# A change to a kernel

A Trainium2 kernel in Tile. Each change is traced through the code before it is run; then its result is given, and at the end why.

## The inputs

The reference program's inputs, by name, type and shape:

~~~text
L0_attn_x: float32 [2, 4096, 256]
L0_attn_time_mix_k: float32 [256]
L0_attn_time_mix_v: float32 [256]
L0_attn_time_mix_r: float32 [256]
L0_attn_W_k: float32 [256, 256]
L0_attn_W_v: float32 [256, 256]
L0_attn_W_r: float32 [256, 256]
L0_attn_W_o: float32 [256, 256]
L0_attn_time_decay: float32 [256]
L0_attn_time_first: float32 [256]
L0_ffn_w1_w: float32 [1024, 256]
L0_ffn_w1_s: float32 [1024]
L0_ffn_w2_w: float32 [1024, 256]
L0_ffn_w2_s: float32 [1024]
L0_ffn_h1_w: float32 [1024, 1024]
L0_ffn_h1_s: float32 [1024]
L0_ffn_h2_w: float32 [1024, 1024]
L0_ffn_h2_s: float32 [1024]
L0_ffn_w3_w: float32 [256, 1024]
L0_ffn_w3_s: float32 [256]
~~~

## The kernel

This version passes the check below.

~~~python
from contextlib import ExitStack
import concourse.bass as bass
import concourse.tile as tile
from concourse import mybir
from concourse._compat import with_exitstack
F32 = mybir.dt.float32
F32R = mybir.dt.float32r
AF = mybir.ActivationFunctionType
ALU = mybir.AluOpType
P = 128
B, T, D, HID = 2, 4096, 256, 1024
TS = 512
ND = D // P
NH = HID // P
NT = T // TS
PIECE = 512
LN_EPS = 1e-5
NEG_CLAMP = -30.0
WKV_EPS = 1e-9
LOG_ZERO = -3.0e38
MK, MV, MR, DECAY, FIRST, S3 = (ND * n for n in range(6))
S1, S2, SH1, SH2 = (6 * ND + NH * n for n in range(4))
NVEC = 6 * ND + 4 * NH
@with_exitstack
def tile_rwkv_block(
    ctx: ExitStack,
    tc: tile.TileContext,
    x: bass.AP,
    vecs: bass.AP,
    w_attn: bass.AP,
    w1: bass.AP,
    w2: bass.AP,
    h1: bass.AP,
    h2: bass.AP,
    w3: bass.AP,
    out: bass.AP,
):
    nc = tc.nc
    flags = ctx.enter_context(tc.tile_pool(name="flags", bufs=1))
    with ExitStack() as inner:
        inexact = split_block(inner, tc, flags, x, vecs, w_attn, w1, w2, h1, h2, w3, out)
    count = nc.values_load(inexact, min_val=0, max_val=1)
    with tc.If(count > 0):
        with ExitStack() as inner:
            general_block(inner, tc, x, vecs, w_attn, w1, w2, h1, h2, w3, out)
def split_block(ctx, tc, flags, x, vecs, w_attn, w1, w2, h1, h2, w3, out):
    nc = tc.nc
    tensor, vector, scalar = nc.tensor, nc.vector, nc.scalar
    const = ctx.enter_context(tc.tile_pool(name="const", bufs=1))
    xpool = ctx.enter_context(tc.tile_pool(name="x", bufs=3))
    wide = ctx.enter_context(tc.tile_pool(name="wide", bufs=4))
    one = ctx.enter_context(tc.tile_pool(name="one", bufs=1))
    tmp = ctx.enter_context(tc.tile_pool(name="tmp", bufs=3))
    hid = ctx.enter_context(tc.tile_pool(name="hid", bufs=16))
    stream = ctx.enter_context(tc.tile_pool(name="stream", bufs=3))
    dram = ctx.enter_context(tc.tile_pool(name="dram", bufs=1, space=bass.MemoryType.DRAM))
    ps_attn = ctx.enter_context(tc.tile_pool(name="ps_attn", bufs=3, space=bass.MemoryType.PSUM))
    ps_ffn = ctx.enter_context(tc.tile_pool(name="ps_ffn", bufs=5, space=bass.MemoryType.PSUM))
    tiles = [(b, n) for b in range(B) for n in range(NT)]
    def hbm(t, b, n):
        return t[b, :, n * TS : (n + 1) * TS].rearrange("(h p) t -> p h t", p=P)
    def load_x(i):
        x_sb = xpool.tile([P, ND, TS], F32, tag="x", name="x_sb")
        nc.sync.dma_start(out=x_sb, in_=hbm(x, *tiles[i]))
        return x_sb
    loaded = {0: load_x(0)}
    vec = const.tile([P, NVEC], F32, name="vec")
    nc.sync.dma_start(out=vec, in_=vecs)
    wa_sb = const.tile([P, 4, ND, D], F32, name="wa_sb")
    nc.sync.dma_start(out=wa_sb, in_=w_attn)
    w1_sb = const.tile([P, ND, HID], F32R, name="w1_sb")
    w2_sb = const.tile([P, ND, HID], F32R, name="w2_sb")
    h1_sb = const.tile([P, NH, HID], F32R, name="h1_sb")
    w3_sb = const.tile([P, NH, D], F32R, name="w3_sb")
    h2_hbm = dram.tile([NH, P, NH, P], F32R, name="h2_hbm")
    for sb, src in ((w1_sb, w1), (w2_sb, w2), (h1_sb, h1)):
        nc.gpsimd.dma_start(out=sb, in_=src)
    for f in range(NH):
        nc.gpsimd.dma_start(out=h2_hbm[f], in_=h2[:, :, f * P : (f + 1) * P])
    nc.gpsimd.dma_start(out=w3_sb, in_=w3)
    mean_w = const.tile([P, P], F32, name="mean_w")
    vector.memset(mean_w, 1.0 / D)
    mean_wr = const.tile([P, P], F32R, name="mean_wr")
    scalar.activation(mean_wr, mean_w, AF.Copy)
    eps = const.tile([P, 1], F32, name="eps")
    vector.memset(eps, LN_EPS)
    unmix = const.tile([P, 3 * ND], F32, name="unmix")
    vector.tensor_scalar(unmix, vec[:, 0 : 3 * ND], -1.0, 1.0, ALU.mult, ALU.add)
    prev = const.tile([P, ND, 1], F32, name="prev")
    log_max = const.tile([P, ND], F32, name="log_max")
    numer = const.tile([P, ND], F32, name="numer")
    pieces = []
    for sb, src in ((w1_sb, w1), (w2_sb, w2), (h1_sb, h1), (w3_sb, w3)):
        n = src.shape[1] * src.shape[2] // PIECE
        sb, src = (t.rearrange("p a b -> p (a b)") for t in (sb, src))
        pieces += [(sb[:, k * PIECE : (k + 1) * PIECE], src[:, k * PIECE : (k + 1) * PIECE]) for k in range(n)]
    rounded = const.tile([P, len(pieces) + NH * (NH * P // PIECE)], F32, name="rounded")
    found = iter(range(rounded.shape[1]))
    def compare(kept, given, shape):
        raw = tmp.tile(shape, F32, tag="full", name="raw")
        nc.sync.dma_start(out=raw, in_=given)
        j = next(found)
        vector.scalar_tensor_tensor(
            raw, raw, 1.0, kept.bitcast(F32), ALU.mult, ALU.not_equal, accum_out=rounded[:, j : j + 1]
        )
    def col(base, j):
        return vec[:, base + j : base + j + 1]
    def product(psum, weights, src):
        n = len(src)
        for c in range(n):
            tensor.matmul(psum, weights(c), src[c], start=c == 0, stop=c == n - 1)
    def split_product(psum, weights, src):
        n = len(src)
        for c in range(n):
            hi, lo = src[c]
            tensor.matmul(psum, weights(c), hi, start=c == 0, stop=False)
            tensor.matmul(psum, weights(c), lo, start=False, stop=c == n - 1)
    def split(hi, lo, full):
        scalar.activation(hi, full, AF.Copy)
        vector.tensor_tensor(lo, full, hi.bitcast(F32), ALU.subtract)
    def average(psum, both, busy):
        if busy:
            parts = one.tile([P, 2, TS], F32R, tag="sc", name="parts")
            split(parts[:, 0, :], parts[:, 1, :], both)
            split_product(psum, lambda c: mean_wr, [(parts[:, 0, :], parts[:, 1, :])])
        else:
            tensor.matmul(psum, mean_w, both, start=True, stop=True)
    def layernorm(src, xc, busy):
        both = one.tile([P, TS], F32, tag="both", name="both")
        vector.tensor_tensor(both, src[:, 0, :], src[:, 1, :], ALU.add)
        mean = ps_attn.tile([P, TS], F32, tag="pa", name="mean")
        average(mean, both, busy)
        for h in range(ND):
            vector.tensor_tensor(xc[:, h, :], src[:, h, :], mean, ALU.subtract)
        yield
        sq = wide.tile([P, ND, TS], F32, tag="wide", name="sq")
        scalar.activation(sq, xc, AF.Square)
        vector.tensor_tensor(sq[:, 0, :], sq[:, 0, :], sq[:, 1, :], ALU.add)
        var = ps_attn.tile([P, TS], F32, tag="pa", name="var")
        average(var, sq[:, 0, :], busy)
        rstd = one.tile([P, TS], F32, tag="both", name="rstd")
        scalar.activation(rstd, var, AF.Sqrt, bias=eps)
        yield
        vector.reciprocal(rstd, rstd)
        for h in range(ND):
            vector.tensor_tensor(xc[:, h, :], xc[:, h, :], rstd, ALU.mult)
        yield
    def wkv(h, k, v, r, y, first):
        w, u = col(DECAY, h), col(FIRST, h)
        lm = one.tile([P, TS + 1], F32, tag="lm", name="lm")
        num = one.tile([P, TS + 1], F32, tag="num", name="num")
        if first:
            vector.memset(lm[:, 0:1], LOG_ZERO)
            vector.memset(num[:, 0:1], 0.0)
        else:
            vector.tensor_copy(lm[:, 0:1], log_max[:, h : h + 1])
            vector.tensor_copy(num[:, 0:1], numer[:, h : h + 1])
        vector.tensor_tensor_scan(
            lm[:, 1:], w.to_broadcast([P, TS]), k, lm[:, 0:1], ALU.add, ALU.max
        )
        vector.tensor_copy(log_max[:, h : h + 1], lm[:, TS:])
        old = lm[:, :TS]
        sc = one.tile([P, 2, TS], F32, tag="sc", name="sc")
        vector.scalar_tensor_tensor(sc[:, 1, :], old, w, k, ALU.add, ALU.subtract)
        vector.tensor_scalar(sc[:, 0, :], sc[:, 1, :], NEG_CLAMP, 0.0, ALU.max, ALU.min)
        vector.tensor_scalar(sc[:, 1, :], sc[:, 1, :], 0.0, -NEG_CLAMP, ALU.max, ALU.min)
        scalar.activation(sc[:, 0, :], sc[:, 0, :], AF.Exp)
        scalar.activation(sc[:, 1, :], sc[:, 1, :], AF.Exp, scale=-1.0)
        so = one.tile([P, 2, TS], F32, tag="so", name="so")
        vector.scalar_tensor_tensor(so[:, 1, :], k, u, old, ALU.add, ALU.subtract)
        vector.tensor_scalar(so[:, 1, :], so[:, 1, :], NEG_CLAMP, -NEG_CLAMP, ALU.max, ALU.min)
        scalar.activation(so[:, 0, :], so[:, 1, :], AF.Sigmoid, scale=-1.0)
        scalar.activation(so[:, 1, :], so[:, 1, :], AF.Sigmoid)
        yield
        vector.tensor_tensor(sc[:, 1, :], sc[:, 1, :], v, ALU.mult)
        vector.tensor_tensor_scan(
            num[:, 1:], sc[:, 0, :], sc[:, 1, :], num[:, 0:1], ALU.mult, ALU.add
        )
        vector.tensor_copy(numer[:, h : h + 1], num[:, TS:])
        yield
        vector.tensor_tensor(so[:, 0, :], so[:, 0, :], num[:, :TS], ALU.mult)
        vector.tensor_tensor(so[:, 1, :], so[:, 1, :], v, ALU.mult)
        yield
        vector.tensor_tensor(so[:, 0, :], so[:, 0, :], so[:, 1, :], ALU.add)
        vector.tensor_tensor(y[:, h, :], so[:, 0, :], r, ALU.mult)
        yield
    def attention(i, got):
        first = tiles[i][1] == 0
        x_sb = loaded.pop(i)
        if i + 1 < len(tiles):
            loaded[i + 1] = load_x(i + 1)
        xn = one.tile([P, ND, TS + 1], F32, tag="xn", name="xn")
        if first:
            vector.memset(xn[:, :, 0:1], 0.0)
        else:
            vector.tensor_copy(xn[:, :, 0:1], prev)
        yield from layernorm(x_sb, xn[:, :, 1:], i > 0)
        vector.tensor_copy(prev, xn[:, :, TS:])
        mixed = []
        for m in range(3):
            mx = wide.tile([P, ND, TS], F32, tag="wide", name="mx")
            for h in range(ND):
                j = m * ND + h
                vector.tensor_scalar(mx[:, h, :], xn[:, h, :TS], unmix[:, j : j + 1], None, ALU.mult)
                vector.scalar_tensor_tensor(
                    mx[:, h, :], xn[:, h, 1:], vec[:, j : j + 1], mx[:, h, :], ALU.mult, ALU.add
                )
            mixed.append([mx[:, h, :] for h in range(ND)])
            yield
        yield
        y = wide.tile([P, ND, TS], F32, tag="wide", name="y")
        for h in range(ND):
            kvr = []
            for m, name in enumerate("kvr"):
                ps = ps_attn.tile([P, TS], F32, tag="pa", name="ps_" + name)
                product(ps, lambda c, m=m: wa_sb[:, m, c, h * P : (h + 1) * P], mixed[m])
                sb = one.tile([P, TS], F32, tag=name, name=name)
                scalar.activation(sb, ps, AF.Sigmoid if name == "r" else AF.Copy)
                kvr.append(sb)
            yield
            yield from wkv(h, *kvr, y, first)
        for h in range(ND):
            ps = ps_attn.tile([P, TS], F32, tag="pa", name="ps_o")
            product(
                ps,
                lambda c: wa_sb[:, 3, c, h * P : (h + 1) * P],
                [y[:, c, :] for c in range(ND)],
            )
            vector.tensor_tensor(x_sb[:, h, :], x_sb[:, h, :], ps, ALU.add)
        yield
        x2 = wide.tile([P, ND, TS], F32, tag="wide", name="x2")
        yield from layernorm(x_sb, x2, i > 0)
        x2_hi = one.tile([P, ND, TS], F32R, tag="x2_hi", name="x2_hi")
        x2_lo = one.tile([P, ND, TS], F32R, tag="x2_lo", name="x2_lo")
        split(x2_hi, x2_lo, x2)
        got[i] = (x_sb, [(x2_hi[:, c, :], x2_lo[:, c, :]) for c in range(ND)])
    def hidden():
        return (
            hid.tile([P, TS], F32R, tag="hi", name="hi"),
            hid.tile([P, TS], F32R, tag="lo", name="lo"),
        )
    def ffn(i, x1, x2):
        if i > 0:
            for kept, given in pieces[2 * (i - 1) : 2 * i]:
                compare(kept, given, [P, PIECE])
        ha = []
        for f in range(NH):
            fs = slice(f * P, (f + 1) * P)
            pa = ps_ffn.tile([P, TS], F32, tag="pf", name="pa")
            split_product(pa, lambda c: w1_sb[:, c, fs], x2)
            pb = ps_ffn.tile([P, TS], F32, tag="pf", name="pb")
            split_product(pb, lambda c: w2_sb[:, c, fs], x2)
            full = tmp.tile([P, TS], F32, tag="full", name="gated")
            scalar.activation(full, pa, AF.Silu, scale=col(S1, f))
            vector.scalar_tensor_tensor(full, pb, col(S2, f), full, ALU.mult, ALU.mult)
            hi, lo = hidden()
            split(hi, lo, full)
            ha.append((hi, lo))
            yield
        for layer, scales in enumerate((SH1, SH2)):
            src, ha = ha, []
            for f in range(NH):
                fs = slice(f * P, (f + 1) * P)
                if layer == 1:
                    block = stream.tile([P, NH, P], F32R, tag="h2", name="h2_sb")
                    nc.sync.dma_start(out=block.bitcast(F32), in_=h2_hbm[f].bitcast(F32))
                ps = ps_ffn.tile([P, TS], F32, tag="pf", name="ph")
                split_product(ps, lambda c: block[:, c, :] if layer else h1_sb[:, c, fs], src)
                hi, lo = hidden()
                scalar.activation(hi, ps, AF.Gelu, scale=col(scales, f))
                full = tmp.tile([P, TS], F32, tag="full", name="full")
                scalar.activation(full, ps, AF.Gelu, scale=col(scales, f))
                vector.tensor_tensor(lo, full, hi.bitcast(F32), ALU.subtract)
                ha.append((hi, lo))
                if layer == 1 and i == f + 1:
                    n = PIECE // P
                    for c in range(0, NH, n):
                        compare(block[:, c : c + n, :], h2[:, c : c + n, fs], [P, n, P])
                yield
        for h in range(ND):
            ps = ps_ffn.tile([P, TS], F32, tag="pf", name="po")
            split_product(ps, lambda c: w3_sb[:, c, h * P : (h + 1) * P], ha)
            vector.scalar_tensor_tensor(
                x1[:, h, :], ps, col(S3, h), x1[:, h, :], ALU.mult, ALU.add
            )
            yield
        nc.sync.dma_start(out=hbm(out, *tiles[i]), in_=x1)
    got = {}
    for _ in attention(0, got):
        pass
    for i in range(len(tiles)):
        ahead = attention(i + 1, got) if i + 1 < len(tiles) else iter(())
        for _ in ffn(i, *got.pop(i)):
            next(ahead, None)
        for _ in ahead:
            pass
        if i == NH:
            assert len(pieces) <= 2 * (len(tiles) - 1)
    total = flags.tile([P, 1], F32, name="total")
    vector.tensor_reduce(total, rounded, mybir.AxisListType.X, ALU.add)
    everywhere = ps_attn.tile([P, 1], F32, tag="pa", name="everywhere")
    tensor.matmul(everywhere, mean_w, total, start=True, stop=True)
    inexact = flags.tile([P, 1], mybir.dt.int32, name="inexact")
    vector.tensor_scalar(inexact, everywhere, 0.0, None, ALU.is_gt)
    return inexact[0:1, 0:1]
def general_block(
    ctx: ExitStack,
    tc: tile.TileContext,
    x: bass.AP,
    vecs: bass.AP,
    w_attn: bass.AP,
    w1: bass.AP,
    w2: bass.AP,
    h1: bass.AP,
    h2: bass.AP,
    w3: bass.AP,
    out: bass.AP,
):
    nc = tc.nc
    tensor, vector, scalar = nc.tensor, nc.vector, nc.scalar
    const = ctx.enter_context(tc.tile_pool(name="const", bufs=1))
    xpool = ctx.enter_context(tc.tile_pool(name="x", bufs=2))
    wide = ctx.enter_context(tc.tile_pool(name="wide", bufs=4))
    one = ctx.enter_context(tc.tile_pool(name="one", bufs=1))
    two = ctx.enter_context(tc.tile_pool(name="two", bufs=2))
    hid = ctx.enter_context(tc.tile_pool(name="hid", bufs=2))
    ps_attn = ctx.enter_context(tc.tile_pool(name="ps_attn", bufs=3, space=bass.MemoryType.PSUM))
    ps_ffn = ctx.enter_context(tc.tile_pool(name="ps_ffn", bufs=5, space=bass.MemoryType.PSUM))
    tiles = [(b, n) for b in range(B) for n in range(NT)]
    def hbm(t, b, n):
        return t[b, :, n * TS : (n + 1) * TS].rearrange("(h p) t -> p h t", p=P)
    def load_x(i):
        x_sb = xpool.tile([P, ND, TS], F32, tag="x", name="x_sb")
        nc.sync.dma_start(out=x_sb, in_=hbm(x, *tiles[i]))
        return x_sb
    loaded = {0: load_x(0)}
    vec = const.tile([P, NVEC], F32, name="vec")
    nc.sync.dma_start(out=vec, in_=vecs)
    wa_sb = const.tile([P, 4, ND, D], F32, name="wa_sb")
    nc.sync.dma_start(out=wa_sb, in_=w_attn)
    w1_sb = const.tile([P, ND, HID], F32, name="w1_sb")
    w2_sb = const.tile([P, ND, HID], F32, name="w2_sb")
    h1_sb = const.tile([P, NH, HID], F32, name="h1_sb")
    h2_sb = const.tile([P, NH, HID], F32, name="h2_sb")
    w3_sb = const.tile([P, NH, D], F32, name="w3_sb")
    for sb, src in ((w1_sb, w1), (w2_sb, w2), (h1_sb, h1), (h2_sb, h2), (w3_sb, w3)):
        nc.sync.dma_start(out=sb, in_=src)
    mean_w = const.tile([P, P], F32, name="mean_w")
    vector.memset(mean_w, 1.0 / D)
    eps = const.tile([P, 1], F32, name="eps")
    vector.memset(eps, LN_EPS)
    unmix = const.tile([P, 3 * ND], F32, name="unmix")
    vector.tensor_scalar(unmix, vec[:, 0 : 3 * ND], -1.0, 1.0, ALU.mult, ALU.add)
    prev = const.tile([P, ND, 1], F32, name="prev")
    log_max = const.tile([P, ND], F32, name="log_max")
    numer = const.tile([P, ND], F32, name="numer")
    def col(base, j):
        return vec[:, base + j : base + j + 1]
    def product(psum, weights, src):
        n = len(src)
        for c in range(n):
            tensor.matmul(psum, weights(c), src[c], start=c == 0, stop=c == n - 1)
    def layernorm(src, dst, xc):
        mean = ps_attn.tile([P, TS], F32, tag="pa", name="mean")
        product(mean, lambda c: mean_w, [src[:, h, :] for h in range(ND)])
        for h in range(ND):
            vector.tensor_tensor(xc[:, h, :], src[:, h, :], mean, ALU.subtract)
        yield
        sq = wide.tile([P, ND, TS], F32, tag="wide", name="sq")
        scalar.activation(sq, xc, AF.Square)
        var = ps_attn.tile([P, TS], F32, tag="pa", name="var")
        product(var, lambda c: mean_w, [sq[:, h, :] for h in range(ND)])
        rstd = one.tile([P, TS], F32, tag="rstd", name="rstd")
        scalar.activation(rstd, var, AF.Sqrt, bias=eps)
        yield
        vector.reciprocal(rstd, rstd)
        for h in range(ND):
            vector.tensor_tensor(dst[:, h, :], xc[:, h, :], rstd, ALU.mult)
        yield
    def wkv(h, k, v, r, y, first):
        w, u = col(DECAY, h), col(FIRST, h)
        lm = one.tile([P, TS + 1], F32, tag="lm", name="lm")
        num = one.tile([P, TS + 1], F32, tag="num", name="num")
        if first:
            vector.memset(lm[:, 0:1], LOG_ZERO)
            vector.memset(num[:, 0:1], 0.0)
        else:
            vector.tensor_copy(lm[:, 0:1], log_max[:, h : h + 1])
            vector.tensor_copy(num[:, 0:1], numer[:, h : h + 1])
        vector.tensor_tensor_scan(
            lm[:, 1:], w.to_broadcast([P, TS]), k, lm[:, 0:1], ALU.add, ALU.max
        )
        vector.tensor_copy(log_max[:, h : h + 1], lm[:, TS:])
        old, new = lm[:, :TS], lm[:, 1:]
        sc = two.tile([P, 2, TS], F32, tag="sc", name="sc")
        vector.scalar_tensor_tensor(sc[:, 0, :], old, w, new, ALU.add, ALU.subtract)
        vector.tensor_tensor(sc[:, 1, :], k, new, ALU.subtract)
        vector.tensor_scalar(sc, sc, NEG_CLAMP, None, ALU.max)
        scalar.activation(sc, sc, AF.Exp)
        peak = one.tile([P, TS], F32, tag="peak", name="peak")
        vector.scalar_tensor_tensor(peak, k, u, old, ALU.add, ALU.max)
        so = two.tile([P, 2, TS], F32, tag="sc", name="so")
        vector.tensor_tensor(so[:, 0, :], old, peak, ALU.subtract)
        vector.scalar_tensor_tensor(so[:, 1, :], k, u, peak, ALU.add, ALU.subtract)
        vector.tensor_scalar(so, so, NEG_CLAMP, None, ALU.max)
        scalar.activation(so, so, AF.Exp)
        yield
        vector.tensor_tensor(sc[:, 1, :], sc[:, 1, :], v, ALU.mult)
        vector.tensor_tensor_scan(
            num[:, 1:], sc[:, 0, :], sc[:, 1, :], num[:, 0:1], ALU.mult, ALU.add
        )
        vector.tensor_copy(numer[:, h : h + 1], num[:, TS:])
        den = one.tile([P, TS], F32, tag="den", name="den")
        vector.tensor_tensor(den, so[:, 0, :], so[:, 1, :], ALU.add)
        vector.tensor_scalar(den, den, WKV_EPS, None, ALU.add)
        yield
        vector.reciprocal(den, den)
        vector.tensor_tensor(so[:, 0, :], so[:, 0, :], num[:, :TS], ALU.mult)
        vector.tensor_tensor(so[:, 1, :], so[:, 1, :], v, ALU.mult)
        yield
        vector.tensor_tensor(so[:, 0, :], so[:, 0, :], so[:, 1, :], ALU.add)
        vector.tensor_tensor(so[:, 0, :], so[:, 0, :], den, ALU.mult)
        vector.tensor_tensor(y[:, h, :], so[:, 0, :], r, ALU.mult)
        yield
    def attention(i, got):
        first = tiles[i][1] == 0
        x_sb = loaded.pop(i)
        if i + 1 < len(tiles):
            loaded[i + 1] = load_x(i + 1)
        xn = one.tile([P, ND, TS + 1], F32, tag="xn", name="xn")
        if first:
            vector.memset(xn[:, :, 0:1], 0.0)
        else:
            vector.tensor_copy(xn[:, :, 0:1], prev)
        xc = wide.tile([P, ND, TS], F32, tag="wide", name="xc")
        yield from layernorm(x_sb, xn[:, :, 1:], xc)
        vector.tensor_copy(prev, xn[:, :, TS:])
        mixed = []
        for m in range(3):
            mx = wide.tile([P, ND, TS], F32, tag="wide", name="mx")
            for h in range(ND):
                j = m * ND + h
                part = one.tile([P, TS], F32, tag="part", name="part")
                vector.tensor_scalar(part, xn[:, h, :TS], unmix[:, j : j + 1], None, ALU.mult)
                vector.scalar_tensor_tensor(
                    mx[:, h, :], xn[:, h, 1:], vec[:, j : j + 1], part, ALU.mult, ALU.add
                )
            mixed.append([mx[:, h, :] for h in range(ND)])
            yield
        y = wide.tile([P, ND, TS], F32, tag="wide", name="y")
        for h in range(ND):
            kvr = []
            for m, name in enumerate("kvr"):
                ps = ps_attn.tile([P, TS], F32, tag="pa", name="ps_" + name)
                product(ps, lambda c, m=m: wa_sb[:, m, c, h * P : (h + 1) * P], mixed[m])
                sb = one.tile([P, TS], F32, tag=name, name=name)
                scalar.activation(sb, ps, AF.Sigmoid if name == "r" else AF.Copy)
                kvr.append(sb)
            yield
            yield from wkv(h, *kvr, y, first)
        x1 = two.tile([P, ND, TS], F32, tag="x1", name="x1")
        for h in range(ND):
            ps = ps_attn.tile([P, TS], F32, tag="pa", name="ps_o")
            product(
                ps,
                lambda c: wa_sb[:, 3, c, h * P : (h + 1) * P],
                [y[:, c, :] for c in range(ND)],
            )
            vector.tensor_tensor(x1[:, h, :], x_sb[:, h, :], ps, ALU.add)
        yield
        x2 = one.tile([P, ND, TS], F32, tag="x2", name="x2")
        yield from layernorm(x1, x2, x2)
        got[i] = (x1, x2)
    def ffn(i, x1, x2):
        src = [x2[:, c, :] for c in range(ND)]
        ha = hid.tile([P, NH, TS], F32, tag="hid", name="ha")
        for f in range(NH):
            fs = slice(f * P, (f + 1) * P)
            pa = ps_ffn.tile([P, TS], F32, tag="pf", name="pa")
            product(pa, lambda c: w1_sb[:, c, fs], src)
            pb = ps_ffn.tile([P, TS], F32, tag="pf", name="pb")
            product(pb, lambda c: w2_sb[:, c, fs], src)
            gate = two.tile([P, TS], F32, tag="gate", name="gate")
            scalar.activation(gate, pa, AF.Silu, scale=col(S1, f))
            vector.scalar_tensor_tensor(ha[:, f, :], pb, col(S2, f), gate, ALU.mult, ALU.mult)
            yield
        for weights, scales in ((h1_sb, SH1), (h2_sb, SH2)):
            src = [ha[:, c, :] for c in range(NH)]
            ha = hid.tile([P, NH, TS], F32, tag="hid", name="ha")
            for f in range(NH):
                ps = ps_ffn.tile([P, TS], F32, tag="pf", name="ph")
                product(ps, lambda c: weights[:, c, f * P : (f + 1) * P], src)
                scalar.activation(ha[:, f, :], ps, AF.Gelu, scale=col(scales, f))
                yield
        src = [ha[:, c, :] for c in range(NH)]
        for h in range(ND):
            ps = ps_ffn.tile([P, TS], F32, tag="pf", name="po")
            product(ps, lambda c: w3_sb[:, c, h * P : (h + 1) * P], src)
            vector.scalar_tensor_tensor(
                x1[:, h, :], ps, col(S3, h), x1[:, h, :], ALU.mult, ALU.add
            )
            yield
        nc.sync.dma_start(out=hbm(out, *tiles[i]), in_=x1)
    got = {}
    for _ in attention(0, got):
        pass
    for i in range(len(tiles)):
        ahead = attention(i + 1, got) if i + 1 < len(tiles) else iter(())
        for _ in ffn(i, *got.pop(i)):
            next(ahead, None)
        for _ in ahead:
            pass
def kernel(**inputs):
    import numpy as _np
    import concourse.bacc as _bacc
    import concourse.tile as _tile
    from concourse.bass_utils import run_bass_kernel_spmd as _run
    given = {k: _np.asarray(v) for k, v in inputs.items()}
    def vector(name):
        return given[name].reshape(-1, P).T
    def weights(name):
        w = given[name]
        return w.T.reshape(-1, P, w.shape[0]).transpose(1, 0, 2)
    arrays = {
        "x": given["L0_attn_x"].transpose(0, 2, 1),
        "vecs": _np.concatenate(
            [vector("L0_attn_time_" + n) for n in ("mix_k", "mix_v", "mix_r", "decay", "first")]
            + [vector(f"L0_ffn_{n}_s") for n in ("w3", "w1", "w2", "h1", "h2")],
            axis=1,
        ),
        "w_attn": _np.stack([weights("L0_attn_W_" + n) for n in "kvro"], axis=1),
    }
    for n in ("w1", "w2", "h1", "h2", "w3"):
        arrays[n] = weights(f"L0_ffn_{n}_w")
    arrays = {f"in_{n}": _np.ascontiguousarray(a) for n, a in arrays.items()}
    nc = _bacc.Bacc("TRN2", target_bir_lowering=False, num_devices=1)
    args = [nc.dram_tensor(n, a.shape, F32, kind="ExternalInput").ap() for n, a in arrays.items()]
    args.append(nc.dram_tensor("out", (B, D, T), F32, kind="ExternalOutput").ap())
    with _tile.TileContext(nc) as tc:
        tile_rwkv_block(tc, *args)
    r = _run(nc, [arrays], core_ids=[0])
    return _np.ascontiguousarray(_np.asarray(r.results[0]["out"]).transpose(0, 2, 1))
~~~

## The check

Each version is built for the chip and then run in the instruction-level simulator with its race detector on. The run must end, and the outputs must be finite and agree with the reference within bounds. A version can fail by a data race, a semaphore race, a deadlock, NaN or inf, wrong values, a read of memory that it has not written, or a refusal by the build. The simulator fills memory that was never written with NaN and refuses most reads of bytes that still belong to an earlier tile. Tile gives a tile its slot at its first write; tiles of one tag take their slots in the order in which the code first writes them, while other ready work may be reordered; a deadlock over slots is found when the kernel is built.

## Change 1, to the kernel above

~~~diff
--- before.py
+++ after.py
@@ -55,19 +55,31 @@
     stream = ctx.enter_context(tc.tile_pool(name="stream", bufs=3))
     dram = ctx.enter_context(tc.tile_pool(name="dram", bufs=1, space=bass.MemoryType.DRAM))
     ps_attn = ctx.enter_context(tc.tile_pool(name="ps_attn", bufs=3, space=bass.MemoryType.PSUM))
-    ps_ffn = ctx.enter_context(tc.tile_pool(name="ps_ffn", bufs=5, space=bass.MemoryType.PSUM))
+    ps_sum = ctx.enter_context(tc.tile_pool(name="ps_sum", bufs=1, space=bass.MemoryType.PSUM))
+    ps_ffn = ctx.enter_context(tc.tile_pool(name="ps_ffn", bufs=4, space=bass.MemoryType.PSUM))
     tiles = [(b, n) for b in range(B) for n in range(NT)]
     def hbm(t, b, n):
         return t[b, :, n * TS : (n + 1) * TS].rearrange("(h p) t -> p h t", p=P)
-    def load_x(i):
+    whole = slice(0, TS)
+    halves = [slice(k * TS // 2, (k + 1) * TS // 2) for k in range(2)]
+    def load_x(i, pieces=((nc.gpsimd, whole),)):
         x_sb = xpool.tile([P, ND, TS], F32, tag="x", name="x_sb")
-        nc.sync.dma_start(out=x_sb, in_=hbm(x, *tiles[i]))
+        for queue, p in pieces:
+            queue.dma_start(out=x_sb[:, :, p], in_=hbm(x, *tiles[i])[:, :, p])
         return x_sb
-    loaded = {0: load_x(0)}
+    ident = hid.tile([P, P], F32, tag="hi", name="ident")
+    nc.gpsimd.memset(ident, 0.0)
+    nc.gpsimd.affine_select(
+        out=ident, in_=ident, compare_op=ALU.not_equal, fill=1.0, base=0, pattern=[[-1, P]], channel_multiplier=1
+    )
+    loaded = {0: load_x(0, list(zip((nc.sync, nc.scalar), halves)))}
     vec = const.tile([P, NVEC], F32, name="vec")
     nc.sync.dma_start(out=vec, in_=vecs)
     wa_sb = const.tile([P, 4, ND, D], F32, name="wa_sb")
-    nc.sync.dma_start(out=wa_sb, in_=w_attn)
+    nc.scalar.dma_start(out=wa_sb[:, 0], in_=w_attn[:, 0])
+    loaded[1] = load_x(1, [(nc.sync, whole)])
+    for m in range(1, 4):
+        nc.sync.dma_start(out=wa_sb[:, m], in_=w_attn[:, m])
     w1_sb = const.tile([P, ND, HID], F32R, name="w1_sb")
     w2_sb = const.tile([P, ND, HID], F32R, name="w2_sb")
     h1_sb = const.tile([P, NH, HID], F32R, name="h1_sb")
@@ -81,9 +93,20 @@
     mean_w = const.tile([P, P], F32, name="mean_w")
     vector.memset(mean_w, 1.0 / D)
     mean_wr = const.tile([P, P], F32R, name="mean_wr")
-    scalar.activation(mean_wr, mean_w, AF.Copy)
+    vector.tensor_copy(mean_wr, mean_w)
     eps = const.tile([P, 1], F32, name="eps")
     vector.memset(eps, LN_EPS)
+    root = const.tile([P, 1], F32, name="root")
+    def load_sqrt_table():
+        return scalar.activation(root, eps, AF.Sqrt)
+    load_sqrt_table()
+    unread = ps_attn.tile([P, TS], F32, tag="pa", name="unread")
+    def keep_warm(n):
+        for _ in range(n):
+            tensor.matmul(
+                unread.rearrange("p (a b) -> p a b", b=P), mean_wr, mean_wr.unsqueeze(1).to_broadcast([P, TS // P, P]),
+                start=True, stop=True,
+            )
     unmix = const.tile([P, 3 * ND], F32, name="unmix")
     vector.tensor_scalar(unmix, vec[:, 0 : 3 * ND], -1.0, 1.0, ALU.mult, ALU.add)
     prev = const.tile([P, ND, 1], F32, name="prev")
@@ -98,7 +121,7 @@
     found = iter(range(rounded.shape[1]))
     def compare(kept, given, shape):
         raw = tmp.tile(shape, F32, tag="full", name="raw")
-        nc.sync.dma_start(out=raw, in_=given)
+        nc.gpsimd.dma_start(out=raw, in_=given)
         j = next(found)
         vector.scalar_tensor_tensor(
             raw, raw, 1.0, kept.bitcast(F32), ALU.mult, ALU.not_equal, accum_out=rounded[:, j : j + 1]
@@ -115,134 +138,246 @@
             hi, lo = src[c]
             tensor.matmul(psum, weights(c), hi, start=c == 0, stop=False)
             tensor.matmul(psum, weights(c), lo, start=False, stop=c == n - 1)
+    marks = {}
     def split(hi, lo, full):
         scalar.activation(hi, full, AF.Copy)
-        vector.tensor_tensor(lo, full, hi.bitcast(F32), ALU.subtract)
-    def average(psum, both, busy):
-        if busy:
-            parts = one.tile([P, 2, TS], F32R, tag="sc", name="parts")
-            split(parts[:, 0, :], parts[:, 1, :], both)
-            split_product(psum, lambda c: mean_wr, [(parts[:, 0, :], parts[:, 1, :])])
-        else:
-            tensor.matmul(psum, mean_w, both, start=True, stop=True)
-    def layernorm(src, xc, busy):
-        both = one.tile([P, TS], F32, tag="both", name="both")
+        marks["split"] = vector.tensor_tensor(lo, full, hi.bitcast(F32), ALU.subtract)
+    def average(psum, both):
+        pieces = one.tile([P, 2, TS], F32R, tag="sums", name="sums")
+        split(pieces[:, 0, :], pieces[:, 1, :], both)
+        split_product(psum, lambda c: mean_wr, [(pieces[:, 0, :], pieces[:, 1, :])])
+    def layernorm(src, new_xc, tag, pause=False):
+        both = one.tile([P, TS], F32, tag=tag, name="both")
+        mean = ps_sum.tile([P, TS], F32, tag="ps", name="mean")
         vector.tensor_tensor(both, src[:, 0, :], src[:, 1, :], ALU.add)
-        mean = ps_attn.tile([P, TS], F32, tag="pa", name="mean")
-        average(mean, both, busy)
+        average(mean, both)
+        if pause:
+            yield
+        xc = new_xc()
         for h in range(ND):
             vector.tensor_tensor(xc[:, h, :], src[:, h, :], mean, ALU.subtract)
         yield
         sq = wide.tile([P, ND, TS], F32, tag="wide", name="sq")
+        var = ps_sum.tile([P, TS], F32, tag="ps", name="var")
+        rstd = one.tile([P, TS], F32, tag=tag, name="rstd")
         scalar.activation(sq, xc, AF.Square)
         vector.tensor_tensor(sq[:, 0, :], sq[:, 0, :], sq[:, 1, :], ALU.add)
-        var = ps_attn.tile([P, TS], F32, tag="pa", name="var")
-        average(var, sq[:, 0, :], busy)
-        rstd = one.tile([P, TS], F32, tag="both", name="rstd")
+        average(var, sq[:, 0, :])
         scalar.activation(rstd, var, AF.Sqrt, bias=eps)
         yield
         vector.reciprocal(rstd, rstd)
         for h in range(ND):
             vector.tensor_tensor(xc[:, h, :], xc[:, h, :], rstd, ALU.mult)
         yield
-    def wkv(h, k, v, r, y, first):
+    def wkv(h, k, v, r, y, first, alone=False):
         w, u = col(DECAY, h), col(FIRST, h)
-        lm = one.tile([P, TS + 1], F32, tag="lm", name="lm")
-        num = one.tile([P, TS + 1], F32, tag="num", name="num")
+        def pair(tag):
+            if alone and h:
+                return [hid.tile([P, TS], F32, tag=t, name=tag) for t in ("hi", "lo")]
+            both = one.tile([P, 2, TS], F32, tag=tag, name=tag)
+            return [both[:, k, :] for k in range(2)]
+        def states(tag):
+            pool, t = (stream, "h2") if alone and h else (one, tag)
+            return pool.tile([P, TS + 1], F32, tag=t, name=tag)
+        lm, num = states("lm"), states("num")
         if first:
             vector.memset(lm[:, 0:1], LOG_ZERO)
             vector.memset(num[:, 0:1], 0.0)
         else:
             vector.tensor_copy(lm[:, 0:1], log_max[:, h : h + 1])
             vector.tensor_copy(num[:, 0:1], numer[:, h : h + 1])
-        vector.tensor_tensor_scan(
-            lm[:, 1:], w.to_broadcast([P, TS]), k, lm[:, 0:1], ALU.add, ALU.max
-        )
+        sc = pair("sc")
+        so = pair("so")
+        vector.tensor_tensor_scan(lm[:, 1:], w.to_broadcast([P, TS]), k, lm[:, 0:1], ALU.add, ALU.max)
+        vector.scalar_tensor_tensor(sc[1], lm[:, 0:TS], w, k, ALU.add, ALU.subtract)
+        vector.tensor_scalar(sc[0], sc[1], NEG_CLAMP, 0.0, ALU.max, ALU.min)
+        vector.tensor_scalar(sc[1], sc[1], 0.0, -NEG_CLAMP, ALU.max, ALU.min)
+        scalar.activation(sc[0], sc[0], AF.Exp)
+        scalar.activation(sc[1], sc[1], AF.Exp, scale=-1.0)
+        vector.scalar_tensor_tensor(so[1], k, u, lm[:, 0:TS], ALU.add, ALU.subtract)
+        vector.tensor_scalar(so[1], so[1], NEG_CLAMP, -NEG_CLAMP, ALU.max, ALU.min)
         vector.tensor_copy(log_max[:, h : h + 1], lm[:, TS:])
-        old = lm[:, :TS]
-        sc = one.tile([P, 2, TS], F32, tag="sc", name="sc")
-        vector.scalar_tensor_tensor(sc[:, 1, :], old, w, k, ALU.add, ALU.subtract)
-        vector.tensor_scalar(sc[:, 0, :], sc[:, 1, :], NEG_CLAMP, 0.0, ALU.max, ALU.min)
-        vector.tensor_scalar(sc[:, 1, :], sc[:, 1, :], 0.0, -NEG_CLAMP, ALU.max, ALU.min)
-        scalar.activation(sc[:, 0, :], sc[:, 0, :], AF.Exp)
-        scalar.activation(sc[:, 1, :], sc[:, 1, :], AF.Exp, scale=-1.0)
-        so = one.tile([P, 2, TS], F32, tag="so", name="so")
-        vector.scalar_tensor_tensor(so[:, 1, :], k, u, old, ALU.add, ALU.subtract)
-        vector.tensor_scalar(so[:, 1, :], so[:, 1, :], NEG_CLAMP, -NEG_CLAMP, ALU.max, ALU.min)
-        scalar.activation(so[:, 0, :], so[:, 1, :], AF.Sigmoid, scale=-1.0)
-        scalar.activation(so[:, 1, :], so[:, 1, :], AF.Sigmoid)
-        yield
-        vector.tensor_tensor(sc[:, 1, :], sc[:, 1, :], v, ALU.mult)
-        vector.tensor_tensor_scan(
-            num[:, 1:], sc[:, 0, :], sc[:, 1, :], num[:, 0:1], ALU.mult, ALU.add
-        )
+        if alone:
+            yield
+        scalar.activation(so[0], so[1], AF.Sigmoid, scale=-1.0)
+        scalar.activation(so[1], so[1], AF.Sigmoid)
+        marks["sigmoid"] = scalar.activation(r, r, AF.Sigmoid)
+        yield
+        vector.tensor_tensor(sc[1], sc[1], v, ALU.mult)
+        vector.tensor_tensor_scan(num[:, 1:], sc[0], sc[1], num[:, 0:1], ALU.mult, ALU.add)
         vector.tensor_copy(numer[:, h : h + 1], num[:, TS:])
         yield
-        vector.tensor_tensor(so[:, 0, :], so[:, 0, :], num[:, :TS], ALU.mult)
-        vector.tensor_tensor(so[:, 1, :], so[:, 1, :], v, ALU.mult)
-        yield
-        vector.tensor_tensor(so[:, 0, :], so[:, 0, :], so[:, 1, :], ALU.add)
-        vector.tensor_tensor(y[:, h, :], so[:, 0, :], r, ALU.mult)
-        yield
-    def attention(i, got):
-        first = tiles[i][1] == 0
+        vector.tensor_tensor(so[0], so[0], num[:, 0:TS], ALU.mult)
+        vector.tensor_tensor(so[1], so[1], v, ALU.mult)
+        vector.tensor_tensor(so[0], so[0], so[1], ALU.add)
+        for p in halves if alone and h else [whole]:
+            vector.tensor_tensor(y[:, h, p], so[0][:, p], r[:, p], ALU.mult)
+        yield
+    def normalise(i):
         x_sb = loaded.pop(i)
         if i + 1 < len(tiles):
             loaded[i + 1] = load_x(i + 1)
-        xn = one.tile([P, ND, TS + 1], F32, tag="xn", name="xn")
-        if first:
-            vector.memset(xn[:, :, 0:1], 0.0)
-        else:
-            vector.tensor_copy(xn[:, :, 0:1], prev)
-        yield from layernorm(x_sb, xn[:, :, 1:], i > 0)
-        vector.tensor_copy(prev, xn[:, :, TS:])
+        xn = []
+        def new_xn():
+            xn.append(one.tile([P, ND, TS + 1], F32, tag="xn", name="xn"))
+            if tiles[i][1] == 0:
+                vector.memset(xn[0][:, :, 0:1], 0.0)
+            else:
+                vector.tensor_copy(xn[0][:, :, 0:1], prev)
+            return xn[0][:, :, 1:]
+        yield from layernorm(x_sb, new_xn, "rstd1", pause=i == 1)
+        vector.tensor_copy(prev, xn[0][:, :, TS:])
+        normal[i] = (x_sb, xn[0])
+    def attention(i):
+        first = tiles[i][1] == 0
+        x_sb, xn = normal.pop(i)
         mixed = []
         for m in range(3):
             mx = wide.tile([P, ND, TS], F32, tag="wide", name="mx")
             for h in range(ND):
                 j = m * ND + h
-                vector.tensor_scalar(mx[:, h, :], xn[:, h, :TS], unmix[:, j : j + 1], None, ALU.mult)
+                vector.tensor_scalar(mx[:, h, :], xn[:, h, 0:TS], unmix[:, j : j + 1], None, ALU.mult)
                 vector.scalar_tensor_tensor(
                     mx[:, h, :], xn[:, h, 1:], vec[:, j : j + 1], mx[:, h, :], ALU.mult, ALU.add
                 )
-            mixed.append([mx[:, h, :] for h in range(ND)])
-            yield
-        yield
+            mixed.append(mx)
+            yield
         y = wide.tile([P, ND, TS], F32, tag="wide", name="y")
         for h in range(ND):
             kvr = []
             for m, name in enumerate("kvr"):
                 ps = ps_attn.tile([P, TS], F32, tag="pa", name="ps_" + name)
-                product(ps, lambda c, m=m: wa_sb[:, m, c, h * P : (h + 1) * P], mixed[m])
-                sb = one.tile([P, TS], F32, tag=name, name=name)
-                scalar.activation(sb, ps, AF.Sigmoid if name == "r" else AF.Copy)
-                kvr.append(sb)
+                product(
+                    ps, lambda c: wa_sb[:, m, c, h * P : (h + 1) * P], [mixed[m][:, c, :] for c in range(ND)]
+                )
+                kvr.append(ps)
             yield
             yield from wkv(h, *kvr, y, first)
         for h in range(ND):
             ps = ps_attn.tile([P, TS], F32, tag="pa", name="ps_o")
-            product(
-                ps,
-                lambda c: wa_sb[:, 3, c, h * P : (h + 1) * P],
-                [y[:, c, :] for c in range(ND)],
-            )
+            product(ps, lambda c: wa_sb[:, 3, c, h * P : (h + 1) * P], [y[:, c, :] for c in range(ND)])
             vector.tensor_tensor(x_sb[:, h, :], x_sb[:, h, :], ps, ALU.add)
         yield
         x2 = wide.tile([P, ND, TS], F32, tag="wide", name="x2")
-        yield from layernorm(x_sb, x2, i > 0)
+        yield from layernorm(x_sb, lambda: x2, "rstd2")
         x2_hi = one.tile([P, ND, TS], F32R, tag="x2_hi", name="x2_hi")
         x2_lo = one.tile([P, ND, TS], F32R, tag="x2_lo", name="x2_lo")
         split(x2_hi, x2_lo, x2)
         got[i] = (x_sb, [(x2_hi[:, c, :], x2_lo[:, c, :]) for c in range(ND)])
+    def bank(k, name):
+        pool, tag = ((ps_sum, "ps"), (ps_ffn, "pf"))[k]
+        return pool.tile([P, TS], F32, tag=tag, name=name)
+    def first_layernorm(src, xc):
+        means = []
+        for k, p in enumerate(halves):
+            mean = bank(k, "mean")[:, 0 : TS // 2]
+            for h in range(ND):
+                marks["mean"] = tensor.matmul(mean, mean_w, src[:, h, p], start=h == 0, stop=h == ND - 1)
+            means.append(mean)
+        yield
+        sq = wide.tile([P, ND, TS], F32, tag="wide", name="sq")
+        for mean, p in zip(means, halves):
+            for h in range(ND):
+                marks["sub"] = vector.tensor_tensor(xc[:, h, p], src[:, h, p], mean, ALU.subtract)
+            marks["square"] = scalar.activation(sq[:, :, p], xc[:, :, p], AF.Square)
+        yield
+        varis = []
+        for p in halves:
+            var = bank(1, "var")
+            for b in range(TS // 2 // P):
+                t = slice(p.start + b * P, p.start + (b + 1) * P)
+                for h in range(ND):
+                    tensor.matmul(var[:, b : b + 1], sq[:, h, t], mean_w[:, 0:1], start=h == 0, stop=h == ND - 1)
+            varis.append(var)
+        for k, (p, var) in enumerate(zip(halves, varis)):
+            each = tmp.tile([P, TS // 2 // P], F32, tag="each", name="each")
+            scalar.activation(each, var[:, 0 : TS // 2 // P], AF.Sqrt, bias=eps)
+            vector.reciprocal(each, each)
+            rstd = bank(k, "rstd")
+            for b in range(TS // 2 // P):
+                marks["rstd"] = tensor.matmul(
+                    rstd[:, b * P : (b + 1) * P], each[:, b : b + 1].to_broadcast([P, P]), ident,
+                    start=True, stop=True,
+                )
+            for h in range(ND):
+                vector.tensor_tensor(xc[:, h, p], xc[:, h, p], rstd[:, 0 : TS // 2], ALU.mult)
+            yield
+    def first_tile():
+        x_sb = loaded.pop(0)
+        xn = wide.tile([P, ND, TS], F32, tag="wide", name="xn0")
+        yield from first_layernorm(x_sb, xn)
+        vector.tensor_copy(prev, xn[:, :, TS - 1 :])
+        scaled = []
+        with tc.issue_after(marks["square"].ins):
+            for m in range(3):
+                pair = []
+                for tag, factors in (("hi", vec), ("lo", unmix)):
+                    ws = hid.tile([P, ND, D], F32, tag=tag, name="ws")
+                    for c in range(ND):
+                        j = m * ND + c
+                        scalar.activation(ws[:, c, :], wa_sb[:, m, c, :], AF.Copy, scale=factors[:, j : j + 1])
+                    pair.append(ws)
+                scaled.append(pair)
+        def mixed_product(ps, m, h, p):
+            now, then = (ws[:, :, h * P : (h + 1) * P] for ws in scaled[m])
+            late = slice(max(p.start, 1), p.stop)
+            early = slice(late.start - 1, late.stop - 1)
+            tensor.matmul(ps[:, p], now[:, 0, :], xn[:, 0, p], start=True, stop=False)
+            for c in range(ND):
+                tensor.matmul(ps[:, late], then[:, c, :], xn[:, c, early], start=False, stop=False)
+            tensor.matmul(ps[:, p], now[:, 1, :], xn[:, 1, p], start=False, stop=True)
+        kvr = [[], []]
+        for m, name in enumerate("kvr"):
+            for h in range(ND):
+                pool, tag = (ps_ffn, "pf") if h else (ps_attn, "pa")
+                ps = pool.tile([P, TS], F32, tag=tag, name="ps_" + name)
+                for p in halves if m == h == 0 else [whole]:
+                    mixed_product(ps, m, h, p)
+                kvr[h].append(ps)
+        y = wide.tile([P, ND, TS], F32, tag="wide", name="y")
+        sides = [wkv(h, *kvr[h], y, True, alone=True) for h in range(ND)]
+        for _ in range(4):
+            for side in sides:
+                next(side)
+        for side in sides:
+            run(side)
+        with tc.issue_after(marks["sigmoid"].ins):
+            load_sqrt_table()
+        banks = [
+            [pool.tile([P, TS], F32, tag=tag, name="ps_o") for pool, tag in kinds]
+            for kinds in (((ps_attn, "pa"), (ps_attn, "pa")), ((ps_attn, "pa"), (ps_ffn, "pf")))
+        ]
+        for c in range(ND):
+            for ps_of, p in zip(banks, halves):
+                for h in range(ND):
+                    tensor.matmul(
+                        ps_of[h][:, p], wa_sb[:, 3, c, h * P : (h + 1) * P], y[:, c, p], start=c == 0, stop=c == ND - 1
+                    )
+        for ps_of, p in zip(banks, halves):
+            for h in range(ND):
+                vector.tensor_tensor(x_sb[:, h, p], x_sb[:, h, p], ps_of[h][:, p], ALU.add)
+        x2 = wide.tile([P, ND, TS], F32, tag="wide", name="x2")
+        x2_hi = one.tile([P, ND, TS], F32R, tag="x2_hi", name="x2_hi")
+        x2_lo = one.tile([P, ND, TS], F32R, tag="x2_lo", name="x2_lo")
+        norm = first_layernorm(x_sb, x2)
+        next(norm)
+        with tc.issue_after(marks["mean"].ins):
+            keep_warm(4)
+        for _ in range(2):
+            next(norm)
+        for p in halves:
+            run(norm) if p is halves[1] else next(norm)
+            split(x2_hi[:, :, p], x2_lo[:, :, p], x2[:, :, p])
+        with tc.issue_after(marks["rstd"].ins):
+            keep_warm(5)
+        got[0] = (x_sb, [(x2_hi[:, c, :], x2_lo[:, c, :]) for c in range(ND)])
     def hidden():
         return (
             hid.tile([P, TS], F32R, tag="hi", name="hi"),
             hid.tile([P, TS], F32R, tag="lo", name="lo"),
         )
     def ffn(i, x1, x2):
-        if i > 0:
-            for kept, given in pieces[2 * (i - 1) : 2 * i]:
-                compare(kept, given, [P, PIECE])
+        checks = pieces[2 * (i - 1) : 2 * i] if i > 0 else []
         ha = []
         for f in range(NH):
             fs = slice(f * P, (f + 1) * P)
@@ -272,6 +407,8 @@
                 scalar.activation(full, ps, AF.Gelu, scale=col(scales, f))
                 vector.tensor_tensor(lo, full, hi.bitcast(F32), ALU.subtract)
                 ha.append((hi, lo))
+                if layer == 0 and f % 4 == 0 and checks:
+                    compare(*checks.pop(), [P, PIECE])
                 if layer == 1 and i == f + 1:
                     n = PIECE // P
                     for c in range(0, NH, n):
@@ -284,18 +421,36 @@
                 x1[:, h, :], ps, col(S3, h), x1[:, h, :], ALU.mult, ALU.add
             )
             yield
-        nc.sync.dma_start(out=hbm(out, *tiles[i]), in_=x1)
-    got = {}
-    for _ in attention(0, got):
-        pass
+        nc.gpsimd.dma_start(out=hbm(out, *tiles[i]), in_=x1)
+    def run(steps):
+        for _ in steps:
+            pass
+    normal, got = {}, {}
+    here, second = first_tile(), normalise(1)
+    keep_warm(7)
+    for _ in range(2):
+        next(here)
+    with tc.issue_after(marks["sub"].ins):
+        next(second)
+    for _ in range(2):
+        next(here)
+    next(second)
+    run(here)
+    with tc.issue_after(marks["split"].ins):
+        next(second)
     for i in range(len(tiles)):
-        ahead = attention(i + 1, got) if i + 1 < len(tiles) else iter(())
-        for _ in ffn(i, *got.pop(i)):
-            next(ahead, None)
-        for _ in ahead:
-            pass
-        if i == NH:
-            assert len(pieces) <= 2 * (len(tiles) - 1)
+        ahead = attention(i + 1) if i + 1 < len(tiles) else iter(())
+        further = normalise(i + 2) if i + 2 < len(tiles) else iter(())
+        for step, _ in enumerate(ffn(i, *got.pop(i))):
+            if i == 0 and step % 2:
+                next(second, None)
+            if step >= NH:
+                next(ahead, None)
+            if step > 2 * NH - 2 and step % 2:
+                next(further, None)
+        run(ahead)
+        run(further)
+    assert len(pieces) <= 2 * (len(tiles) - 1)
     total = flags.tile([P, 1], F32, name="total")
     vector.tensor_reduce(total, rounded, mybir.AxisListType.X, ALU.add)
     everywhere = ps_attn.tile([P, 1], F32, tag="pa", name="everywhere")
~~~

### Trace

1. Hunks in order.
 - Pools: `ps_ffn` goes from 5 to 4 banks, and `ps_sum` is added with 1.
 - Loads: `load_x` takes a list of queues and column pieces. `ident` is placed in `hid` tag "hi". `wa_sb` is loaded in four parts, and x tile 1 is loaded early.
 - Constants: `mean_wr` moves to the vector engine. `root` and `unread` (tag "pa") are new, with `keep_warm`.
 - `compare` moves its DMA to gpsimd.
 - `layernorm` takes `new_xc`, a tag and `pause`.
 - `wkv` reads k, v and r from PSUM, and with `alone` borrows "hi", "lo" and "h2" slots.
 - `attention` is divided into `normalise` and `attention`; `first_layernorm` and `first_tile` are new.
 - `ffn` moves its comparisons. The driver interleaves `first_tile`, `normalise(1)` and the steady loop.

2. PSUM total: 3 (`ps_attn`) + 1 (`ps_sum`) + 4 (`ps_ffn`) = 8 banks, each tile [P, 512] F32 = 2 KiB. That matches the eight banks per partition.

3. Shared SBUF tags. "hi" and "lo" slots are 512 × 4 = 2048 B. `ident` takes 512 B, and `ws` [P, 2, 256] F32 takes 2048 B, so neither enlarges the slot. "h2" blocks are 8 × 128 × 4 = 4096 B, and the borrowed `lm` and `num` are 513 × 4 = 2052 B. In "hi" the first writes are `ident`, three `ws`, `sc[0]` and `so[0]`, which is 6, then eight `hidden` tiles, which is 14 of 16. The third layer of writes needs slots whose readers all lie in `first_tile`, so they come free.

4. Does `unread` starve "pa"? `keep_warm(7)` writes it first and `keep_warm(5)` writes it last, so it holds one of three banks through `first_tile`. For h = 0, `ps_k` and `ps_v` take the other two and `ps_r` needs a third. The last read of k is `vector.scalar_tensor_tensor(so[1], k, u, lm[:, 0:TS], ...)`, which needs no r. It can run while the r product waits, and it frees k's bank. `ps_o` has the same shape: `banks` names three "pa" tiles, two fit, and the c = 1 products on the first pair do not depend on the third tile. Their adds then free the banks. No cycle follows.

5. Operands in `wkv`. Each vector instruction that reads k, v or r has its other tensors in SBUF (`lm`, `sc`, `so`, `w`), so at most one tensor input is in PSUM. That is the limit the Trainium skill's PSUM page gives for VectorE. `scalar.activation(r, r, AF.Sigmoid)` writes F32 in PSUM, a 4-byte dtype. GpSimd computes only on `ident`, in SBUF, and issues DMAs.

6. `mixed_product` at t = 0: `late` starts at 1 and `early` at 0, so column 0 gets only the `now` terms. That equals a zero previous column. For p = 256:512, `early` is 255:511, inside `xn`. The first matmul covers `p` with start=True. For m = h = 0 the two halves share one bank, but the first half's group is issued and closed before the second one's start, so the cleared bits do no harm. In `first_layernorm`, the `var` columns are also closed one at a time.

7. Who writes `prev` before its first read? The writers are `vector.tensor_copy(prev, xn[:, :, TS - 1 :])` in `first_tile`, after `yield from first_layernorm(x_sb, xn)` has finished, and `vector.tensor_copy(prev, xn[0][:, :, TS:])` at the end of `normalise`. The reader is in `new_xn`: `vector.tensor_copy(xn[0][:, :, 0:1], prev)` when `tiles[i][1] != 0`.

8. Count the yields of `first_tile`. `first_layernorm` yields after the means (1), after the squares (2), after half 0 of the rstd loop (3) and after half 1 of it (4). `first_tile` has no yield of its own, so the copy into `prev` is emitted only on the fifth resume.

9. Run the driver by hand.
 - `for _ in range(2): next(here)` stops `here` at yields 1 and 2.
 - `next(second)` enters `normalise(1)`, which pops x tile 1, loads tile 2, and emits `both` and the `mean` average. With `pause=i == 1` it then stops before `xc = new_xc()`.
 - The second `for _ in range(2): next(here)` reaches yields 3 and 4. The copy into `prev` is still not emitted.
 - The bare `next(second)` resumes at `xc = new_xc()`. `tiles[1]` is (0, 1), so `tiles[1][1] == 0` is false and the copy from `prev` is emitted here.
 - Only then does `run(here)` emit the fifth resume, with the first write of `prev`.

10. Can scheduling repair that order? Dependencies follow the order in which the code issues accesses. The read comes first and the write second, so the later write is a write after a read, and nothing lets the read see it. `prev` comes from `const`, and no memset covers it. The bytes read, `prev[:, :, 0:1]`, have no earlier writer. Under the slot rule the tile has not even had its first write. If the read were let through, column 0 of `xn` for tile 1 would hold NaN, and `mixed`, k, v and r at t = 512 would carry it into the output.

11. Does `ps_sum` with one buffer lock up in the same stretch? `mean` of tile 1 holds it from the paused step, and `rstd = bank(0, "rstd")` of `first_tile` wants it next. The subtracts that free it are issued later, in the bare `next(second)`, but they depend only on x tile 1, `mean` and the slot of `xn`. They can go ahead of the waiting rstd work. That closes as possible to schedule.

12. Remaining places. In the steady loop, `normalise(i+2)` reads `prev` after `normalise(i+1)` has written it, because `run(further)` finishes each one; tile 2 follows `second`. For i = 0, odd steps 1, 3, ... resume `second`, whose last part sets `normal[1]`. `next(ahead)` starts at step 8, so `normal.pop(1)` finds it. `checks.pop()` takes two pieces at f = 0 and f = 4, the same two per tile as before.

13. Weighing. The "pa" and "ps" slot questions close by dependency. The read of `prev` is fixed by Python generator order and occurs on every schedule, ahead of any wrong number it would cause. The expected first failure is a read of memory that was never written, with a builder refusal or a NaN as less likely ways for the same fault to show itself.

Verdict before the run: it reads memory that it has not written, or goes out of bounds (chance of passing: 5 in 100).

### Result

The version read memory that it had not written, or went out of bounds.

~~~text
RuntimeError: Attempt to read data for sbuf tensor prev_135 (id: 20) accessed memory that's uninitialized
~~~

## Trying a fix

Steps 7 to 10 found this fault: prev_135 (id: 20) in the message is the const tile `prev`, read by the copy in `new_xn` before any write. The read must follow `first_tile`'s write; column 0 is needed only by the mixes, so the copy can wait until the layernorm ends.

~~~diff
--- before.py
+++ after.py
@@ -221,10 +221,10 @@
         def new_xn():
             xn.append(one.tile([P, ND, TS + 1], F32, tag="xn", name="xn"))
-            if tiles[i][1] == 0:
-                vector.memset(xn[0][:, :, 0:1], 0.0)
-            else:
-                vector.tensor_copy(xn[0][:, :, 0:1], prev)
             return xn[0][:, :, 1:]
         yield from layernorm(x_sb, new_xn, "rstd1", pause=i == 1)
+        if tiles[i][1] == 0:
+            vector.memset(xn[0][:, :, 0:1], 0.0)
+        else:
+            vector.tensor_copy(xn[0][:, :, 0:1], prev)
         vector.tensor_copy(prev, xn[0][:, :, TS:])
         normal[i] = (x_sb, xn[0])
~~~

For tile 1 the copy now comes at step 3 of `ffn(0)`, after `run(here)` has written `prev`, and just before `prev` is overwritten, so every tile still gets its predecessor's column. The layernorm reads only columns 1 onward. The subtracts that free `ps_sum` gain no dependency, and no space total changes. What remains is a numeric or race fault in the large change that the early stop hid. Chance of passing: 87 in 100.

The patched version passed the check.

The run confirms that `prev` is written before tile 1 reads it, and that no fault hidden behind the early stop fails the check; the patched version was not run on a chip. The patch cures the fault and leaves tile 1's early subtracts in place, giving up only the early write of column 0, whether copy or memset. The forecast's "every tile still gets its predecessor's column" is false for the first tile of each batch: its previous column is zero.

## Why change 1 failed

The deciding rule comes from generator order in the code, together with the check's stated refusal of unwritten reads: Tile derives dependencies from the order of issue, so a write issued later cannot supply a read. Before the change, `for _ in attention(0, got):` ran the attention part of tile 0, with its write of `prev`, to its end before `attention(1)` began. A chip would be harmed too: column 0 of tile 1's `xn` would take whatever bytes were there (not run).

The trace in hindsight. Steps 8 to 10 decided it, and the recount agrees. The counts of step 3 hold: `pair` is called for both `sc` and `so`, and for h = 1 each call puts one tile in "hi", which gives 6 with `ident` and three `ws`; the first layer of `ffn` brings that to 14 of 16. Its "third layer of writes" is right only if the writes of `first_tile` count as the first layer: the second layer of `ffn` is the first to wrap, since 6 + 16 = 22 exceeds 16, and it reuses the six slots of `first_tile`. The third layer of `ffn` itself reuses slots whose readers lie in `ffn`. The patched version keeps the lines of step 4 and the subtracts of step 11 and passes, which settles those slot doubts for the build.

To carry over. When a kernel's issue order comes from interleaved Python generators, count the yields against each `next` and confirm that the write of carried state such as `prev` is issued before the read that needs it.
